# A change to a kernel

A Trainium2 kernel in Tile for eight cores. Each change is traced through the code before it is run; then its result is given, and at the end why.

## The inputs

From the reference program:

~~~python
kernel_name = 'mk_seq_postln_d1_jaxref_r8_dfd1be'
_drawn_inputs = setup_float32
def setup_float32(seed: int=0):
    np.random.seed(seed)
    _w = jnp.asarray
    def _L0_attn_setup():
        import jax, jax.numpy as jnp
        import numpy as np
        EPS = 1e-06
        def _rmsnorm(x, w):
            ms = jnp.mean(jnp.square(x), axis=-1, keepdims=True)
            return x * jax.lax.rsqrt(ms + EPS) * w
        key = jax.random.key(0)
        k1, k2, k3 = jax.random.split(key, 3)
        B, T, D = (4, 512, 128)
        d_inner = D
        x = jax.random.normal(k1, (B, T, D), dtype=jnp.float32)
        w_norm = jnp.ones((D,), dtype=jnp.float32)
        W_in = jax.random.normal(k2, (D, 3 * d_inner), dtype=jnp.float32) / np.sqrt(D)
        lambda_log = jnp.full((d_inner,), -0.5, dtype=jnp.float32)
        W_out = jax.random.normal(k3, (d_inner, D), dtype=jnp.float32) / np.sqrt(d_inner)
        return {'x': x, 'w_norm': w_norm, 'W_in': W_in, 'lambda_log': lambda_log, 'W_out': W_out}
    _L0_attn_in = _L0_attn_setup()
    def _L0_ffn_setup():
        import jax, jax.numpy as jnp
        import numpy as np
        HIDDEN = 128
        INTER = 256
        NUM_EXPERTS = 8
        TOPK = 2
        STD = 0.02
        key = jax.random.key(0)
        k1, k2, k3, k4 = jax.random.split(key, 4)
        return {'hidden_states': jax.random.normal(k1, (1, 256, HIDDEN), dtype=jnp.float32), 'w1': jax.random.normal(k2, (NUM_EXPERTS, 2 * INTER, HIDDEN), dtype=jnp.float32) * STD, 'w2': jax.random.normal(k3, (NUM_EXPERTS, HIDDEN, INTER), dtype=jnp.float32) * STD, 'router_w': jax.random.normal(k4, (NUM_EXPERTS, HIDDEN), dtype=jnp.float32) * STD}
    _L0_ffn_in = _L0_ffn_setup()
    _d = {'L0_attn_x': _L0_attn_in['x'], 'L0_attn_w_norm': _L0_attn_in['w_norm'], 'L0_attn_W_in': _L0_attn_in['W_in'], 'L0_attn_lambda_log': _L0_attn_in['lambda_log'], 'L0_attn_W_out': _L0_attn_in['W_out'], 'L0_ffn_w1': _L0_ffn_in['w1'], 'L0_ffn_w2': _L0_ffn_in['w2'], 'L0_ffn_router_w': _L0_ffn_in['router_w']}
    _x0 = _d['L0_attn_x']
    _d['L0_attn_x'] = jax.random.normal(jax.random.fold_in(jax.random.key(0), 1), (8, 1024, 128), dtype=_x0.dtype)
    del _x0
    return _d
def setup_float32(seed=0):
    import zlib
    import numpy as np
    out = dict(_drawn_inputs(seed))
    spreads = {'L0_attn_w_norm': (1.0, 0.6), 'L0_attn_lambda_log': (-0.5, 0.6)}
    factors = {'L0_ffn_w1': 8.0, 'L0_ffn_w2': 8.0, 'L0_ffn_router_w': 8.0}
    for name, (base, spread) in spreads.items():
        noise = np.random.default_rng([zlib.crc32(name.encode()), seed]).standard_normal(out[name].shape)
        drawn = base * np.exp(spread * noise) if base else spread * noise
        out[name] = jnp.asarray(drawn.astype(out[name].dtype))
    for name, factor in factors.items():
        out[name] = (out[name] * factor).astype(out[name].dtype)
    return out
def setup_inputs():
    return {k: jnp.asarray(v).astype(jnp.bfloat16) for k, v in setup_float32(0).items()}
~~~

## The kernel

This version passes the check below.

~~~python
import ml_dtypes
import numpy as np
import concourse.bass as bass
import concourse.tile as tile
from concourse import mybir
from concourse.libnrt import PhysicalAddress, get_dma_mask_from_physical, logical_to_physical_core_id
BF = mybir.dt.bfloat16
F32 = mybir.dt.float32
AF = mybir.ActivationFunctionType
OP = mybir.AluOpType
AX = mybir.AxisListType
ET = mybir.EngineType
NCH = 4
TC = 256
J = 2
P = 128
PRINT = True
PACE = 0.8
def input_shard_spec():
    return {"L0_attn_x": (("core_a", "core_b", "hbm"), None, None)}
def _route(arm, rank):
    node = getattr(arm.pa, "node_id", 0)
    tgt = int(logical_to_physical_core_id(arm.logical - rank, node))
    pa = PhysicalAddress.from_phys(tgt, node)
    return pa.pnc, pa.rid, get_dma_mask_from_physical(arm.pa.phys, tgt)
def _arrivals(arm):
    node = getattr(arm.pa, "node_id", 0)
    n = 0
    for r in range(1, 8):
        src = int(logical_to_physical_core_id(arm.logical + r, node))
        n += get_dma_mask_from_physical(src, arm.pa.phys).bit_count()
    return n
class Plan:
    OUT = {"PE": 0.20, "POOL": 0.08, "ACT": 0.13, "DVE": 0.12, "SP": 0.0}
    TICK = 3.41
    def __init__(self, banks):
        self.ops = []
        self.banks = banks
        self.ready = {}
    def op(self, alts, r=(), w=(), bank=None, due=None, cols=0, ext=0.0):
        self.ops.append(dict(alts=alts, r=list(r), w=list(w), bank=bank, due=due, cols=cols, ext=ext, i=len(self.ops)))
    def order(self):
        ops = self.ops
        writers, readers = {}, {}
        for o in ops:
            for v in o["w"]:
                writers.setdefault(v, []).append(o)
        for o in ops:
            o["pred"] = {}
            for v in o["r"]:
                assert v in writers or v in self.ready, v
                for p in writers.get(v, []):
                    if p is not o:
                        o["pred"][p["i"]] = p
                readers.setdefault(v, []).append(o)
            o["succ"] = []
        for o in ops:
            for p in o["pred"].values():
                p["succ"].append(o)
        indeg = {o["i"]: len(o["pred"]) for o in ops}
        topo = [o for o in ops if not indeg[o["i"]]]
        for o in topo:
            for q in o["succ"]:
                indeg[q["i"]] -= 1
                if not indeg[q["i"]]:
                    topo.append(q)
        assert len(topo) == len(ops)
        for o in reversed(topo):
            c = min(x[1] for x in o["alts"]) + o["ext"] + 0.13
            l = o["due"] if o["due"] is not None else 1e9
            for q in o["succ"]:
                l = min(l, q["lst"])
            o["lst"] = l - c
        holders = {}
        for o in ops:
            if o["bank"]:
                v = o["w"][0]
                holders[v] = dict(tag=o["bank"], left={q["i"] for q in readers.get(v, []) + writers[v]})
        freeat = {t: [0.0] * n for t, n in self.banks.items()}
        efree, fin, eng_of = {}, {}, {}
        todo = dict((o["i"], o) for o in ops)
        seq, ticks, warm = [], {}, {}
        def rate(t):
            k = int(t / self.TICK)
            if ticks.get(k - 1, 0) >= 3060:
                return 2.4 if ticks.get(k - 2, 0) < 3060 else 1.95
            return 1.2
        while todo:
            best = None
            for o in todo.values():
                if any(p in todo for p in o["pred"]):
                    continue
                if o["bank"] and not freeat[o["bank"]]:
                    continue
                base = max([self.ready.get(v, 0.0) for v in o["r"]] + [0.0])
                if o["bank"]:
                    base = max(base, min(freeat[o["bank"]]))
                for eng, cost, fn in o["alts"]:
                    t = base
                    for p in o["pred"]:
                        pe = eng_of[p]
                        lat = self.OUT[pe]
                        if pe == "PE" and eng == "PE":
                            lat = 0.0
                        elif eng == "PE":
                            lat = max(0.0, lat - 0.05)
                        t = max(t, fin[p] + lat)
                    t = max(t, efree.get(eng, 0.0))
                    k = (round(t / 0.08), o["lst"], o["i"])
                    if best is None or k < best[0]:
                        best = (k, o, eng, cost, fn, t)
            _, o, eng, cost, fn, t = best
            if eng == "PE":
                cost = o["cols"] / 1000.0 / rate(t)
                kk = int(t / self.TICK)
                ticks[kk] = ticks.get(kk, 0) + o["cols"]
            if o["bank"]:
                f = freeat[o["bank"]]
                f.remove(min(f))
            efree[eng] = t + cost
            fin[o["i"]] = t + cost + o["ext"]
            eng_of[o["i"]] = eng
            del todo[o["i"]]
            seq.append((t, fn, eng, cost, o))
            for v, h in holders.items():
                if o["i"] in h["left"]:
                    h["left"].discard(o["i"])
                    if not h["left"]:
                        freeat[h["tag"]].append(fin[o["i"]] + self.OUT[eng])
        return seq
def kernel(tc, ins, outs):
    nc = tc.nc
    V, S, G, T = nc.vector, nc.scalar, nc.gpsimd, nc.tensor
    out = outs[0]
    x = ins["L0_attn_x"][0]
    PSUM = bass.MemoryType.PSUM
    cnp = np.zeros((P, P + J * 136), dtype=np.float32)
    cnp[:, :P] = np.eye(P)
    cnp[0, P:] = np.tile(np.concatenate([np.zeros(P), np.arange(8) * -4e-6]), J)
    cst_d = nc.inline_tensor(cnp.astype(ml_dtypes.bfloat16), name="cst_c")
    with (
        tc.tile_pool(name="const", bufs=1) as cst,
        tc.tile_pool(name="keep", bufs=NCH) as kp,
        tc.tile_pool(name="work", bufs=3) as wk,
        tc.tile_pool(name="ring", bufs=6) as rg,
        tc.tile_pool(name="dr", bufs=NCH, space=bass.MemoryType.DRAM) as dr,
        tc.tile_pool(name="psg", bufs=2, space=PSUM) as psg,
        tc.tile_pool(name="psy", bufs=2, space=PSUM) as psy,
        tc.tile_pool(name="pso", bufs=2, space=PSUM) as pso,
        tc.tile_pool(name="psm", bufs=2, space=PSUM) as psm,
    ):
        xt = cst.tile([P, NCH, J, P], BF, name="xt")
        xv = x.rearrange("(c p j) d -> p c j d", c=NCH, p=P)
        cc_ = cst.tile([P, P + J * 136], BF, name="cc_")
        win = cst.tile([P, 384], BF, name="win")
        wn = cst.tile([P, 1], BF, name="wn")
        ll = cst.tile([P, 1], BF, name="ll")
        wout = cst.tile([P, P], BF, name="wout")
        rw = cst.tile([8, P], BF, name="rw")
        nc.sync.dma_start(xt[:, 0], xv[:, 0])
        nc.scalar.dma_start(cc_[:], cst_d[:, :])
        nc.sync.dma_start(win[:], ins["L0_attn_W_in"][:, :])
        nc.sync.dma_start(wn[:], ins["L0_attn_w_norm"].rearrange("(p o) -> p o", o=1))
        nc.sync.dma_start(xt[:, 1:], xv[:, 1:])
        nc.sync.dma_start(rw[:], ins["L0_ffn_router_w"][:, :])
        nc.sync.dma_start(ll[:], ins["L0_attn_lambda_log"].rearrange("(p o) -> p o", o=1))
        nc.sync.dma_start(wout[:], ins["L0_attn_W_out"][:, :])
        w1n = cst.tile([P, 8, 4, P], BF, name="w1n")
        w2n = cst.tile([P, 8, 256], BF, name="w2n")
        w1v = ins["L0_ffn_w1"].rearrange("e (b p) d -> p e b d", p=P)
        w2v = ins["L0_ffn_w2"].rearrange("e h i -> h e i")
        for q in range(4):
            nc.sync.dma_start(w1n[:, 2 * q : 2 * q + 2], w1v[:, 2 * q : 2 * q + 2])
            if q % 2 == 0:
                nc.sync.dma_start(w2n[:, 2 * q : 2 * q + 4], w2v[:, 2 * q : 2 * q + 4])
        eye = cc_[:, :P]
        recv = [cst.tile([P, 7, TC], BF, name=f"recv{c}") for c in range(NCH)]
        pools = {"g": psg, "y": psy, "m": psm, "o": pso}
        D = {}
        plan = Plan({"g": 2, "y": 2, "m": 2, "o": 2})
        plan.ready = dict(x0=2.4, eye=2.9, win=3.3, wn=3.4, x123=4.3, rw=4.4, ll=4.7, wout=5.0,
                          w1_0=6.6, w1_1=6.6, w1_2=8.8, w1_3=8.8, w1_4=10.3, w1_5=10.3, w1_6=12.4, w1_7=12.4,
                          w2_0=7.4, w2_1=7.4, w2_2=7.4, w2_3=7.4, w2_4=11.0, w2_5=11.0, w2_6=11.0, w2_7=11.0)
        xk = lambda c: "x0" if c == 0 else "x123"
        def kt(name, shape, dt, pool=None, **k):
            D[name] = (pool or cst).tile(shape, dt, name=name, **k)
            return D[name]
        def ps(name, shape, dt, tag):
            D[name] = pools[tag].tile(shape, dt, name="ps_" + tag, tag=tag)
            return D[name]
        def one(eng, cost, fn, **k):
            plan.op([(eng, cost, fn)], **k)
        def pe(cols, fn, **k):
            plan.op([("PE", cols / 1950.0, fn)], cols=cols, **k)
        ones = kt("ones", [1, P], BF)
        mhalf = kt("mhalf", [P, 8], F32)
        wins = kt("wins", [P, 384], BF)
        RX, RXl = kt("RX", [P, 136], BF), kt("RXl", [P, 8], BF)
        RH, RHl = kt("RH", [P, 136], BF), kt("RHl", [P, 8], BF)
        wnf, rj, rm, rc = kt("wnf", [P, 1], F32), kt("rj", [8, P], F32), kt("rm", [8, 1], F32), kt("rc", [8, P], F32)
        hl, lt, lq, rT = kt("hl", [8, 2, P], BF), kt("lt", [P, 1], F32), kt("lq", [P, 1], F32), kt("rT", [P, 16 + P], BF)
        WT = kt("WT", [P, 8, 768], BF)
        one("POOL", 0.14, lambda: G.memset(ones[:], 1.0), w=["ones"])
        one("POOL", 0.04, lambda: G.memset(mhalf[:], -0.5), w=["mhalf"])
        one("ACT", 1.3, lambda: S.preload_act_table(AF.Gelu), w=["tabg"])
        one("DVE", 0.07, lambda: V.tensor_scalar(wnf[:], wn[:], float(np.sqrt(P)), None, OP.mult), r=["wn"], w=["wnf"])
        one("DVE", 0.23, lambda: V.tensor_scalar(wins[:], win[:], wnf[:], None, OP.mult), r=["win", "wnf"], w=["wins"])
        plan.op([("DVE", 0.10, lambda: V.tensor_scalar(RX[:, :P], eye, 2.0, None, OP.mult)),
                 ("POOL", 0.49, lambda: G.tensor_scalar(RX[:, :P], eye, 2.0, None, OP.mult))], r=["eye"], w=["RX1"])
        one("ACT", 0.3, lambda: S.activation(rj[:], rw[:], AF.Copy, scale=1.0 / P, accum_out=rm[:]), r=["rw", "tabg"], w=["rm"])
        one("POOL", 0.57, lambda: G.tensor_scalar(rc[:], rw[:], rm[:], None, OP.subtract), r=["rw", "rm"], w=["rc"])
        one("POOL", 0.23, lambda: G.tensor_copy(hl[:, 0], rc[:]), r=["rc"], w=["hl0"])
        one("POOL", 0.38, lambda: G.tensor_tensor(hl[:, 1], rc[:], hl[:, 0], OP.subtract), r=["rc", "hl0"], w=["hl1"])
        one("ACT", 0.1, lambda: S.activation(lt[:], ll[:], AF.Tanh, scale=0.5), r=["ll", "tabg"], w=["lt"])
        one("DVE", 0.07, lambda: V.tensor_scalar(lq[:], lt[:], -0.125, -0.125, OP.mult, OP.add), r=["lt"], w=["lq"])
        one("DVE", 0.163, lambda: V.tensor_scalar(RH[:, :P], wout[:], lq[:], None, OP.mult), r=["wout", "lq"], w=["RH1"])
        def f():
            pt = ps("rwp", [P, 16 + P], BF, "m")
            for i in range(2):
                T.transpose(pt[:, i * 8 : i * 8 + 8], hl[:, i], cc_[:8, :8])
            T.transpose(pt[:, 16:], RH[:, :P], eye)
        pe(256, f, r=["hl0", "hl1", "RH1", "eye"], w=["rwp"], bank="m")
        one("DVE", 0.14, lambda: V.tensor_copy(rT[:], D["rwp"][:]), r=["rwp"], w=["rT"])
        plan.op([("DVE", 0.07, lambda: V.tensor_scalar(RX[:, P:], rT[:, 0:8], 2.0, None, OP.mult)),
                 ("POOL", 0.19, lambda: G.tensor_scalar(RX[:, P:], rT[:, 0:8], 2.0, None, OP.mult))], r=["rT"], w=["RX2"])
        plan.op([("DVE", 0.07, lambda: V.tensor_scalar(RXl[:], rT[:, 8:16], 2.0, None, OP.mult)),
                 ("POOL", 0.19, lambda: G.tensor_scalar(RXl[:], rT[:, 8:16], 2.0, None, OP.mult))], r=["rT"], w=["RXl"])
        def f():
            pw = ps("pw", [P, 8], F32, "m")
            T.matmul(pw[:], rT[:, 16:], rT[:, 0:8], start=True, stop=False)
            T.matmul(pw[:], rT[:, 16:], rT[:, 8:16], start=False, stop=True)
        pe(128, f, r=["rT"], w=["pw"], bank="m")
        one("DVE", 0.075, lambda: V.tensor_copy(RH[:, P:], D["pw"][:]), r=["pw"], w=["RH2"])
        one("DVE", 0.08, lambda: V.tensor_tensor(RHl[:], D["pw"][:], RH[:, P:], OP.subtract), r=["pw", "RH2"], w=["RHl"])
        def weights(e):
            k = f"wp{e}"
            def f():
                pw = ps(k, [P, 768], BF, "m")
                for b in range(4):
                    T.transpose(pw[:, b * P : (b + 1) * P], w1n[:, e, b], eye)
                for h in range(2):
                    T.transpose(pw[:, 512 + h * P : 512 + (h + 1) * P], w2n[:, e, h * P : (h + 1) * P], eye)
            pe(768, f, r=[f"w1_{e}", f"w2_{e}", "eye"], w=[k], bank="m")
            plan.op([("ACT", 0.69, lambda: S.copy(WT[:, e], D[k][:])),
                     ("DVE", 0.465, lambda: V.tensor_copy(WT[:, e], D[k][:]))], r=[k, "tabg"], w=[f"W{e}"])
        def w1T(e, gy, h):
            o = gy * 256 + h * P
            return WT[:, e, o : o + P]
        def w2T(e, h):
            return WT[:, e, 512 + h * P : 512 + (h + 1) * P]
        def stage_a(c):
            n = lambda s: f"{s}{c}"
            ss = kt(n("ss"), [P, J], F32)
            isq = kt(n("isq"), [P, J], F32)
            rstd = kt(n("rstd"), [P, J], F32)
            xn = kt(n("xn"), [P, J, P], BF)
            xnT, xT = kt(n("xnT"), [P, TC], BF), kt(n("xT"), [P, TC], BF)
            tg, gv = kt(n("tg"), [P, 2, TC], F32), kt(n("gv"), [P, TC], F32)
            aa, m1, un = kt(n("aa"), [P, TC], F32), kt(n("m1"), [P, TC], F32), kt(n("un"), [P, TC], F32)
            for j in range(J):
                xj = xt[:, c, j]
                sq = kt(n("sq") + str(j), [P, P], BF)
                plan.op([("DVE", 0.202, lambda j=j, xj=xj, sq=sq: V.scalar_tensor_tensor(
                             sq[:], xj, 1.0, xj, OP.mult, OP.mult, accum_out=ss[:, j : j + 1])),
                         ("ACT", 0.293, lambda j=j, xj=xj, sq=sq: S.activation(
                             sq[:], xj, AF.Square, accum_out=ss[:, j : j + 1]))], r=[xk(c), "tabg"] if c else [xk(c)], w=[n("ss") + str(j)])
            def f():
                G.tensor_scalar(isq[:], ss[:], P * 1e-6, None, OP.add)
                G.tensor_tensor(rstd[:], isq[:], mhalf[:, :J], OP.pow)
            one("POOL", 0.95, f, r=[n("ss") + "0", n("ss") + "1", "mhalf"], w=[n("rstd")])
            for j in range(J):
                plan.op([("DVE", 0.163, lambda j=j: V.tensor_scalar(xn[:, j], xt[:, c, j], rstd[:, j : j + 1], None, OP.mult)),
                         ("ACT", 0.29, lambda j=j: S.activation(xn[:, j], xt[:, c, j], AF.Copy, scale=rstd[:, j : j + 1]))],
                        r=[xk(c), n("rstd"), "tabg"], w=[n("xn") + str(j)])
            def f():
                pt = ps(n("pt"), [P, TC], BF, "m")
                for j in range(J):
                    T.transpose(pt[:, j * P : (j + 1) * P], xn[:, j], eye)
            pe(256, f, r=[n("xn") + "0", n("xn") + "1", "eye"], w=[n("pt")], bank="m")
            plan.op([("DVE", 0.198, lambda: V.tensor_copy(xnT[:], D[n("pt")][:])),
                     ("ACT", 0.264, lambda: S.copy(xnT[:], D[n("pt")][:]))], r=[n("pt"), "tabg"], w=[n("xnT")])
            def f():
                pt = ps(n("px_"), [P, TC], BF, "m")
                for j in range(J):
                    T.transpose(pt[:, j * P : (j + 1) * P], xt[:, c, j], eye)
            pe(256, f, r=[xk(c), "eye"], w=[n("px_")], bank="m")
            plan.op([("DVE", 0.198, lambda: V.tensor_copy(xT[:], D[n("px_")][:])),
                     ("ACT", 0.264, lambda: S.copy(xT[:], D[n("px_")][:]))], r=[n("px_"), "tabg"], w=[n("xT")])
            def mm(o, k, start, stop):
                T.matmul(o.rearrange("e (p j) -> e p j", j=J), wins[:, k * P : (k + 1) * P],
                         xnT[:].rearrange("d (j p) -> d p j", j=J), start=start, stop=stop)
            def f():
                pg = ps(n("pg_"), [P, 2, TC], F32, "g")
                mm(pg[:, 0], 0, True, False)
                mm(pg[:, 1], 1, False, True)
            pe(512, f, r=["wins", n("xnT")], w=[n("pg_")], bank="g")
            def f():
                mm(ps(n("pv_"), [P, TC], F32, "y")[:], 2, True, True)
            pe(256, f, r=["wins", n("xnT")], w=[n("pv_")], bank="y")
            one("ACT", 0.478, lambda: S.activation(tg[:], D[n("pg_")][:], AF.Tanh, scale=0.5), r=[n("pg_"), "tabg"], w=[n("tg")])
            one("ACT", 0.264, lambda: S.activation(gv[:], D[n("pv_")][:], AF.Gelu), r=[n("pv_"), "tabg"], w=[n("gv")])
            one("POOL", 0.363, lambda: G.tensor_scalar(aa[:], tg[:, 0], 0.5, 0.5, OP.mult, OP.add), r=[n("tg")], w=[n("aa")])
            one("DVE", 0.335, lambda: V.scalar_tensor_tensor(m1[:], tg[:, 1], 1.0, gv[:], OP.add, OP.mult), r=[n("tg"), n("gv")], w=[n("m1")])
            one("DVE", 0.335, lambda: V.scalar_tensor_tensor(un[:], tg[:, 0], -1.0, m1[:], OP.add, OP.mult), r=[n("tg"), n("m1")], w=[n("un")])
        def layer_norm(c, src, dst, k, due=None):
            n = lambda s: f"{s}{k}_{c}"
            bs, mv = kt(n("bs"), [P, J, 6], F32), kt(n("mv"), [P, J, 2], F32)
            isq, r, nm = kt(n("iv"), [P, J], F32), kt(n("r"), [P, J], F32), kt(n("nm"), [P, J], F32)
            def f():
                for j in range(J):
                    V.bn_stats(bs[:, j], D[src][:, j, :P])
                for j in range(J):
                    V.bn_aggr(mv[:, j], bs[:, j])
            one("DVE", 0.72, f, r=[src], w=[n("mv")])
            def f():
                G.tensor_scalar(isq[:], mv[:, :, 1], 1e-5, None, OP.add)
                G.tensor_tensor(r[:], isq[:], mhalf[:, :J], OP.pow)
            one("POOL", 0.95, f, r=[n("mv"), "mhalf"], w=[n("r")])
            one("DVE", 0.08, lambda: V.scalar_tensor_tensor(nm[:], mv[:, :, 0], -1.0, r[:], OP.mult, OP.mult), r=[n("mv"), n("r")], w=[n("nm")])
            for j in range(J):
                plan.op([("ACT", 0.344, lambda j=j: S.activation(dst[:, j], D[src][:, j, :P], AF.Identity,
                                                                scale=r[:, j : j + 1], bias=nm[:, j : j + 1])),
                         ("DVE", 0.319, lambda j=j: V.tensor_scalar(dst[:, j], D[src][:, j, :P], r[:, j : j + 1],
                                                                   nm[:, j : j + 1], OP.mult, OP.add))],
                        r=[src, n("r"), n("nm")], w=[n("y") + str(j)])
            return [n("y") + str(j) for j in range(J)], n("r"), r
        bc = lambda t: t.broadcast_to([P, J, 8])
        def stage_b(c):
            n = lambda s: f"{s}{c}"
            h, x1, x1T = kt(n("h"), [P, TC], BF), kt(n("x1"), [P, J, P], BF), kt(n("x1T"), [P, TC], BF)
            hp = 0.0 if c == 0 else D[f"h{c - 1}"][:, TC - 1 : TC]
            one("DVE", 0.64, lambda: V.tensor_tensor_scan(h[:], D[n("aa")][:], D[n("un")][:], hp, OP.mult, OP.add),
                r=[n("aa"), n("un")] + ([f"h{c - 1}"] if c else []), w=[n("h")])
            def f():
                pz = ps(n("pz"), [P, J, 136], F32, "m")
                T.matmul(pz[:].rearrange("p j n -> p (j n)"), ones[:], cc_[0:1, P:], start=True, stop=False)
                hv = h[:].rearrange("e (p j) -> e j p", j=J)
                for j in range(J):
                    xl = D[n("xT")][:, j * P : (j + 1) * P]
                    T.matmul(pz[:, j], xl, RX[:], start=False, stop=False)
                    T.matmul(pz[:, j, P:], xl, RXl[:], start=False, stop=False)
                for j in range(J):
                    T.matmul(pz[:, j], hv[:, j], RH[:], start=False, stop=False)
                    T.matmul(pz[:, j, P:], hv[:, j], RHl[:], start=False, stop=j == J - 1)
            pe(1072, f, r=["ones", "eye", n("xT"), "RX1", "RX2", "RXl", "RH1", "RH2", "RHl", n("h")], w=[n("pz")], bank="m")
            ys, rk, r1 = layer_norm(c, n("pz"), x1, "a")
            l, m8, z = kt(n("l"), [P, J, 8], F32), kt(n("m8"), [P, J, 8], F32), kt(n("z"), [P, J, 8], F32)
            one("DVE", 0.085, lambda: V.tensor_tensor(l[:], D[n("pz")][:, :, P:], bc(r1[:].unsqueeze(2)), OP.mult), r=[n("pz"), rk], w=[n("l")])
            def f():
                px = ps(n("px"), [P, TC], BF, "m")
                for j in range(J):
                    T.transpose(px[:, j * P : (j + 1) * P], x1[:, j], eye)
            pe(256, f, r=ys + ["eye"], w=[n("px")], bank="m")
            plan.op([("DVE", 0.198, lambda: V.tensor_copy(x1T[:], D[n("px")][:])),
                     ("ACT", 0.264, lambda: S.copy(x1T[:], D[n("px")][:]))], r=[n("px")], w=[n("x1T")])
            t3 = lambda s: kt(n(s), [P, J, 8], F32)
            th, sel, den, rden, ex, sx = t3("th"), t3("sel"), t3("den"), t3("rden"), t3("ex"), t3("sx")
            sme, rs = kt(n("sme"), [P, J], F32), kt(n("rs"), [P, J], F32)
            cw = kt(n("cw"), [P, 8, J], BF)
            d = lambda cost, fn, r, w: one("DVE", cost, fn, r=[n(q) for q in r], w=[n(w)])
            def f():
                for j in range(J):
                    V.max(m8[:, j], l[:, j])
            d(0.155, f, ["l"], "m8")
            d(0.085, lambda: V.tensor_tensor(z[:], l[:], bc(m8[:, :, 0:1]), OP.subtract), ["l", "m8"], "z")
            one("ACT", 0.107, lambda: S.activation(th[:], z[:], AF.Tanh, scale=0.5), r=[n("z"), "tabg"], w=[n("th")])
            plan.op([("DVE", 0.085, lambda: V.tensor_tensor(sel[:], l[:], bc(m8[:, :, 1:2]), OP.is_ge))], r=[n("l"), n("m8")], w=[n("sel")])
            d(0.077, lambda: V.tensor_scalar(den[:], th[:], -1.0, 1.0, OP.mult, OP.add), ["th"], "den")
            d(0.169, lambda: V.reciprocal(rden[:], den[:]), ["den"], "rden")
            d(0.085, lambda: V.scalar_tensor_tensor(ex[:], th[:], 1.0, rden[:], OP.add, OP.mult), ["th", "rden"], "ex")
            d(0.085, lambda: V.tensor_reduce(sme[:], ex[:], axis=AX.X, op=OP.add), ["ex"], "sme")
            d(0.081, lambda: V.reciprocal(rs[:], sme[:]), ["sme"], "rs")
            d(0.085, lambda: V.tensor_tensor(sx[:], sel[:], ex[:], OP.mult), ["sel", "ex"], "sx")
            d(0.085, lambda: V.tensor_tensor(cw[:].rearrange("p e j -> p j e"), sx[:], bc(rs[:].unsqueeze(2)), OP.mult), ["sx", "rs"], "cw")
            if c:
                ct, cbc = kt(n("ct"), [8 * J, P], BF), kt(n("cbc"), [P, 8, TC], BF)
                def f():
                    pc = ps(n("pc"), [8 * J, P], BF, "m")
                    T.transpose(pc[:], cw[:].rearrange("p e j -> p (e j)"), eye)
                pe(128, f, r=[n("cw"), "eye"], w=[n("pc")], bank="m")
                plan.op([("ACT", 0.16, lambda: S.copy(ct[:], D[n("pc")][:])),
                         ("DVE", 0.2, lambda: V.tensor_copy(ct[:], D[n("pc")][:]))], r=[n("pc")], w=[n("ct")])
                def f():
                    cd = dr.tile([8 * J, P], BF, name=n("cd"))
                    nc.sync.dma_start(cd[:], ct[:])
                    nc.sync.dma_start(cbc[:].rearrange("p e t -> p (e t)"),
                                      cd[:].rearrange("a b -> (a b)").partition_broadcast(P))
                one("SP", 0.5, f, r=[n("ct")], w=[n("cbc")], ext=5.5)
        left = {}
        first = {}
        def po_mm(c, j, lhsT, rhs):
            st = first.pop(c, False)
            left[c] -= 1
            T.matmul(D[f"po{c}"][:, j], lhsT, rhs, start=st, stop=left[c] == 0)
        def po_get(c):
            if f"po{c}" not in D:
                ps(f"po{c}", [P, J, P], F32, "o")
                first[c] = True
                left[c] = J + 8 * J * 2
        def unit(c, e):
            n = lambda s: f"{s}{c}_{e}"
            u = 8 * c + e
            due = PACE * u
            def f():
                cb = ps(n("cb"), [P, TC], F32, "m")
                for j in range(J):
                    T.matmul(cb[:, j * P : (j + 1) * P], D[f"cw{c}"][:, e, j : j + 1].broadcast_to([P, P]), eye,
                             start=j == 0, stop=j == J - 1)
            if c == 0:
                pe(256, f, r=[f"cw{c}", "eye"], w=[n("cb")], bank="m")
                def f():
                    V.tensor_tensor(kt(n("xs"), [P, TC], BF)[:], D[f"x1T{c}"][:], D[n("cb")][:], OP.mult)
                one("DVE", 0.335, f, r=[f"x1T{c}", n("cb")], w=[n("xs")])
            else:
                def fx(eng):
                    eng.tensor_tensor(kt(n("xs"), [P, TC], BF)[:], D[f"x1T{c}"][:], D[f"cbc{c}"][:, e], OP.mult)
                plan.op([("POOL", 0.625, lambda: fx(G)), ("DVE", 0.202, lambda: fx(V))], r=[f"x1T{c}", f"cbc{c}"], w=[n("xs")])
            def f():
                pg = ps(n("pg"), [P, 2, TC], F32, "g")
                for h in range(2):
                    T.matmul(pg[:, h], w1T(e, 0, h), D[f"x1T{c}"][:], start=h == 0, stop=h == 1)
            pe(512, f, r=[f"x1T{c}", f"W{e}"], w=[n("pg")], bank="g")
            one("ACT", 0.478, lambda: S.activation(kt(n("sg"), [P, 2, TC], BF)[:], D[n("pg")][:], AF.Silu), r=[n("pg"), "tabs"], w=[n("sg")])
            def f():
                py = ps(n("py"), [P, 2, TC], F32, "y")
                for h in range(2):
                    T.matmul(py[:, h], w1T(e, 1, h), D[n("xs")][:], start=h == 0, stop=h == 1)
            pe(512, f, r=[n("xs"), f"W{e}"], w=[n("py")], bank="y")
            one("DVE", 0.602, lambda: V.tensor_tensor(kt(n("gg"), [P, 2, TC], BF)[:], D[n("py")][:], D[n("sg")][:], OP.mult),
                r=[n("py"), n("sg")], w=[n("gg")])
            def f():
                for j in range(J):
                    for h in range(2):
                        po_mm(c, j, D[n("gg")][:, h, j * P : (j + 1) * P], w2T(e, h))
            pe(512, f, r=[n("gg"), f"W{e}", f"poz{c}"], w=[f"po{c}"], due=due)
        def unit0(c):
            def f():
                po_get(c)
                for j in range(J):
                    po_mm(c, j, D[f"x1T{c}"][:, j * P : (j + 1) * P], eye)
            pe(256, f, r=[f"x1T{c}", "eye"], w=[f"po{c}", f"poz{c}"], bank="o")
        def finish(c):
            ot = kt(f"ot{c}", [P, J, P], BF)
            ys, _, _ = layer_norm(c, f"po{c}", ot, "b")
            ov = out.rearrange("b (c p j) d -> c p b (j d)", c=NCH, p=P)[c]
            def f():
                for arm in tc.SwitchCoreId([ET.Pool, ET.SP], n=128):
                    rank = arm.logical % 8
                    if rank:
                        pid, rid, mask = _route(arm, rank)
                        cc.remote_dma(
                            recv[c][:, rank - 1], ot[:].rearrange("p j d -> p (j d)"),
                            remote_sem=cc.sems[c], pid=pid, routing_id=rid, dma_engine_mask=mask,
                        )
                    else:
                        if c == 0:
                            cc.wait_entry_barrier(synchronizes=[recv[c][:]])
                        cc.wait_inc(cc.sems[c], _arrivals(arm), acquire=[recv[c][:]])
                        nc.sync.dma_start(ov[:, 0], ot[:].rearrange("p j d -> p (j d)"))
                        nc.sync.dma_start(ov[:, 1:], recv[c][:])
            one("POOL", 0.8, f, r=ys, w=[f"sent{c}"], due=PACE * (8 * c + 12))
        for c in range(NCH):
            stage_a(c)
        plan.op([("ACT", 1.3, lambda: S.preload_act_table(AF.Silu))], r=[f"gv{c}" for c in range(NCH)], w=["tabs"])
        for e in range(8):
            weights(e)
        for c in range(NCH):
            stage_b(c)
        for c in range(NCH):
            unit0(c)
            for e in range(8):
                unit(c, e)
            finish(c)
        seq = plan.order()
        if PRINT:
            for t, fn, eng, cost, o in seq:
                print(f"PLAN {t + 8.55:8.3f} {eng:5s} {cost:6.3f} {o['lst']:8.2f} {o['w']}")
        with tc.collective(
            replica_groups=[list(range(8))], shared_outs=[r[:] for r in recv], sems=NCH
        ) as cc:
            with tc.manual_schedule(engines={ET.PE, ET.Activation, ET.DVE, ET.Pool}):
                for _, fn, _, _, _ in seq:
                    fn()
~~~

## The check

Each version is built for the chip and then run in the instruction-level simulator with its race detector on. The run must end, and the outputs must be finite and agree with the reference within bounds. A version can fail by a data race, a semaphore race, a deadlock, NaN or inf, wrong values, a read of memory that it has not written, or a refusal by the build. The simulator fills memory that was never written with NaN and refuses most reads of bytes that still belong to an earlier tile. Tile gives a tile its slot at its first write; tiles of one tag take their slots in the order in which the code first writes them, while other ready work may be reordered; a deadlock over slots is found when the kernel is built. The race detector takes semaphore waits and drains, with what follows from them, as order. Queue order serves between TensorE's matmuls and transposes, except in the row-tile case below; on another engine it does not order a compute instruction's write after an earlier compute instruction's read, whatever the distance. It also counts as data races, when nothing orders them, two engines on one PSUM bank and 32-partition quadrant, reads included; two matmuls from different row tiles of one tiling mode into one bank and quadrant; and two Pool instructions in which different Q7 cores both read or both write the same 16 partitions, the cores being counted from each operand's start partition. A wait on an engine's compute instruction covers its earlier compute instructions. Most reads of SBUF or PSUM bytes last written under another tensor's name are refused, padding included.

## Change 1, to the kernel above

~~~diff
--- before.py
+++ after.py
@@ -14,7 +14,9 @@
 TC = 256
 J = 2
 P = 128
-PRINT = True
+NCB = 4
+NWARM = 40
+VIA_ACT = ()
 PACE = 0.8
 def input_shard_spec():
     return {"L0_attn_x": (("core_a", "core_b", "hbm"), None, None)}
@@ -95,6 +97,7 @@
                 base = max([self.ready.get(v, 0.0) for v in o["r"]] + [0.0])
                 if o["bank"]:
                     base = max(base, min(freeat[o["bank"]]))
+                cand = []
                 for eng, cost, fn in o["alts"]:
                     t = base
                     for p in o["pred"]:
@@ -106,12 +109,15 @@
                             lat = max(0.0, lat - 0.05)
                         t = max(t, fin[p] + lat)
                     t = max(t, efree.get(eng, 0.0))
-                    k = (round(t / 0.08), o["lst"], o["i"])
-                    if best is None or k < best[0]:
-                        best = (k, o, eng, cost, fn, t)
+                    if eng == "PE":
+                        cost = o["cols"] / 1000.0 / rate(t)
+                    cand.append((t + cost, t, eng, cost, fn))
+                fi, t, eng, cost, fn = min(cand, key=lambda q: q[0])
+                k = (round(t / 0.08), o["lst"], o["i"])
+                if best is None or k < best[0]:
+                    best = (k, o, eng, cost, fn, t)
             _, o, eng, cost, fn, t = best
             if eng == "PE":
-                cost = o["cols"] / 1000.0 / rate(t)
                 kk = int(t / self.TICK)
                 ticks[kk] = ticks.get(kk, 0) + o["cols"]
             if o["bank"]:
@@ -134,9 +140,9 @@
     out = outs[0]
     x = ins["L0_attn_x"][0]
     PSUM = bass.MemoryType.PSUM
-    cnp = np.zeros((P, P + J * 136), dtype=np.float32)
+    cnp = np.zeros((P, P + J * 144), dtype=np.float32)
     cnp[:, :P] = np.eye(P)
-    cnp[0, P:] = np.tile(np.concatenate([np.zeros(P), np.arange(8) * -4e-6]), J)
+    cnp[0, P:] = np.tile(np.concatenate([np.zeros(P), np.arange(8) * -4e-6, np.zeros(8)]), J)
     cst_d = nc.inline_tensor(cnp.astype(ml_dtypes.bfloat16), name="cst_c")
     with (
         tc.tile_pool(name="const", bufs=1) as cst,
@@ -151,7 +157,7 @@
     ):
         xt = cst.tile([P, NCH, J, P], BF, name="xt")
         xv = x.rearrange("(c p j) d -> p c j d", c=NCH, p=P)
-        cc_ = cst.tile([P, P + J * 136], BF, name="cc_")
+        cc_ = cst.tile([P, P + J * 144], BF, name="cc_")
         win = cst.tile([P, 384], BF, name="win")
         wn = cst.tile([P, 1], BF, name="wn")
         ll = cst.tile([P, 1], BF, name="ll")
@@ -192,13 +198,13 @@
             plan.op([(eng, cost, fn)], **k)
         def pe(cols, fn, **k):
             plan.op([("PE", cols / 1950.0, fn)], cols=cols, **k)
-        ones = kt("ones", [1, P], BF)
+        ones = kt("ones", [P, P], BF)
         mhalf = kt("mhalf", [P, 8], F32)
         wins = kt("wins", [P, 384], BF)
-        RX, RXl = kt("RX", [P, 136], BF), kt("RXl", [P, 8], BF)
-        RH, RHl = kt("RH", [P, 136], BF), kt("RHl", [P, 8], BF)
-        wnf, rj, rm, rc = kt("wnf", [P, 1], F32), kt("rj", [8, P], F32), kt("rm", [8, 1], F32), kt("rc", [8, P], F32)
-        hl, lt, lq, rT = kt("hl", [8, 2, P], BF), kt("lt", [P, 1], F32), kt("lq", [P, 1], F32), kt("rT", [P, 16 + P], BF)
+        RX = kt("RX", [P, 144], BF)
+        RH = kt("RH", [P, 144], BF)
+        wnf, lt, lq = kt("wnf", [P, 1], F32), kt("lt", [P, 1], F32), kt("lq", [P, 1], F32)
+        rwT, rc, rhl, woT = kt("rwT", [P, 8], BF), kt("rc", [P, 8], F32), kt("rhl", [P, 2, 8], BF), kt("woT", [P, P], BF)
         WT = kt("WT", [P, 8, 768], BF)
         one("POOL", 0.14, lambda: G.memset(ones[:], 1.0), w=["ones"])
         one("POOL", 0.04, lambda: G.memset(mhalf[:], -0.5), w=["mhalf"])
@@ -207,31 +213,26 @@
         one("DVE", 0.23, lambda: V.tensor_scalar(wins[:], win[:], wnf[:], None, OP.mult), r=["win", "wnf"], w=["wins"])
         plan.op([("DVE", 0.10, lambda: V.tensor_scalar(RX[:, :P], eye, 2.0, None, OP.mult)),
                  ("POOL", 0.49, lambda: G.tensor_scalar(RX[:, :P], eye, 2.0, None, OP.mult))], r=["eye"], w=["RX1"])
-        one("ACT", 0.3, lambda: S.activation(rj[:], rw[:], AF.Copy, scale=1.0 / P, accum_out=rm[:]), r=["rw", "tabg"], w=["rm"])
-        one("POOL", 0.57, lambda: G.tensor_scalar(rc[:], rw[:], rm[:], None, OP.subtract), r=["rw", "rm"], w=["rc"])
-        one("POOL", 0.23, lambda: G.tensor_copy(hl[:, 0], rc[:]), r=["rc"], w=["hl0"])
-        one("POOL", 0.38, lambda: G.tensor_tensor(hl[:, 1], rc[:], hl[:, 0], OP.subtract), r=["rc", "hl0"], w=["hl1"])
         one("ACT", 0.1, lambda: S.activation(lt[:], ll[:], AF.Tanh, scale=0.5), r=["ll", "tabg"], w=["lt"])
         one("DVE", 0.07, lambda: V.tensor_scalar(lq[:], lt[:], -0.125, -0.125, OP.mult, OP.add), r=["lt"], w=["lq"])
         one("DVE", 0.163, lambda: V.tensor_scalar(RH[:, :P], wout[:], lq[:], None, OP.mult), r=["wout", "lq"], w=["RH1"])
-        def f():
-            pt = ps("rwp", [P, 16 + P], BF, "m")
-            for i in range(2):
-                T.transpose(pt[:, i * 8 : i * 8 + 8], hl[:, i], cc_[:8, :8])
-            T.transpose(pt[:, 16:], RH[:, :P], eye)
-        pe(256, f, r=["hl0", "hl1", "RH1", "eye"], w=["rwp"], bank="m")
-        one("DVE", 0.14, lambda: V.tensor_copy(rT[:], D["rwp"][:]), r=["rwp"], w=["rT"])
-        plan.op([("DVE", 0.07, lambda: V.tensor_scalar(RX[:, P:], rT[:, 0:8], 2.0, None, OP.mult)),
-                 ("POOL", 0.19, lambda: G.tensor_scalar(RX[:, P:], rT[:, 0:8], 2.0, None, OP.mult))], r=["rT"], w=["RX2"])
-        plan.op([("DVE", 0.07, lambda: V.tensor_scalar(RXl[:], rT[:, 8:16], 2.0, None, OP.mult)),
-                 ("POOL", 0.19, lambda: G.tensor_scalar(RXl[:], rT[:, 8:16], 2.0, None, OP.mult))], r=["rT"], w=["RXl"])
+        pe(64, lambda: T.transpose(ps("rwp", [P, 8], BF, "m")[:], rw[:], cc_[:8, :8]), r=["rw", "eye"], w=["rwp"], bank="m")
+        one("DVE", 0.07, lambda: V.tensor_copy(rwT[:], D["rwp"][:]), r=["rwp"], w=["rwT"])
+        pe(64, lambda: T.matmul(ps("rws", [P, 8], F32, "m")[:], ones[:], rwT[:], start=True, stop=True), r=["rwT", "ones"], w=["rws"], bank="m")
+        one("DVE", 0.08, lambda: V.scalar_tensor_tensor(rc[:], D["rws"][:], -1.0 / P, rwT[:], OP.mult, OP.add), r=["rws", "rwT"], w=["rc"])
+        one("DVE", 0.07, lambda: V.tensor_copy(rhl[:, 0], rc[:]), r=["rc"], w=["rhl0"])
+        one("DVE", 0.08, lambda: V.tensor_tensor(rhl[:, 1], rc[:], rhl[:, 0], OP.subtract), r=["rc", "rhl0"], w=["rhl"])
+        one("DVE", 0.07, lambda: V.tensor_scalar(RX[:, P:], rhl[:].rearrange("p a b -> p (a b)"), 2.0, None, OP.mult), r=["rhl", "rhl0"], w=["RX2"])
+        pe(128, lambda: T.transpose(ps("wop", [P, P], BF, "m")[:], RH[:, :P], eye), r=["RH1", "eye"], w=["wop"], bank="m")
+        plan.op([("DVE", 0.13, lambda: V.tensor_copy(woT[:], D["wop"][:])),
+                 ("ACT", 0.16, lambda: S.copy(woT[:], D["wop"][:]))], r=["wop", "tabg"], w=["woT"])
         def f():
             pw = ps("pw", [P, 8], F32, "m")
-            T.matmul(pw[:], rT[:, 16:], rT[:, 0:8], start=True, stop=False)
-            T.matmul(pw[:], rT[:, 16:], rT[:, 8:16], start=False, stop=True)
-        pe(128, f, r=["rT"], w=["pw"], bank="m")
-        one("DVE", 0.075, lambda: V.tensor_copy(RH[:, P:], D["pw"][:]), r=["pw"], w=["RH2"])
-        one("DVE", 0.08, lambda: V.tensor_tensor(RHl[:], D["pw"][:], RH[:, P:], OP.subtract), r=["pw", "RH2"], w=["RHl"])
+            T.matmul(pw[:], woT[:], rhl[:, 0], start=True, stop=False)
+            T.matmul(pw[:], woT[:], rhl[:, 1], start=False, stop=True)
+        pe(128, f, r=["woT", "rhl0", "rhl"], w=["pw"], bank="m")
+        one("DVE", 0.075, lambda: V.tensor_copy(RH[:, P : P + 8], D["pw"][:]), r=["pw"], w=["RH2"])
+        one("DVE", 0.08, lambda: V.tensor_tensor(RH[:, P + 8 :], D["pw"][:], RH[:, P : P + 8], OP.subtract), r=["pw", "RH2"], w=["RH3"])
         def weights(e):
             k = f"wp{e}"
             def f():
@@ -316,7 +317,11 @@
                 G.tensor_scalar(isq[:], mv[:, :, 1], 1e-5, None, OP.add)
                 G.tensor_tensor(r[:], isq[:], mhalf[:, :J], OP.pow)
             one("POOL", 0.95, f, r=[n("mv"), "mhalf"], w=[n("r")])
-            one("DVE", 0.08, lambda: V.scalar_tensor_tensor(nm[:], mv[:, :, 0], -1.0, r[:], OP.mult, OP.mult), r=[n("mv"), n("r")], w=[n("nm")])
+            def f():
+                G.tensor_scalar(nm[:], mv[:, :, 0], -1.0, None, OP.mult)
+                G.tensor_tensor(nm[:], nm[:], r[:], OP.mult)
+            plan.op([("DVE", 0.08, lambda: V.scalar_tensor_tensor(nm[:], mv[:, :, 0], -1.0, r[:], OP.mult, OP.mult)),
+                     ("POOL", 0.4, f)], r=[n("mv"), n("r")], w=[n("nm")])
             for j in range(J):
                 plan.op([("ACT", 0.344, lambda j=j: S.activation(dst[:, j], D[src][:, j, :P], AF.Identity,
                                                                 scale=r[:, j : j + 1], bias=nm[:, j : j + 1])),
@@ -332,20 +337,23 @@
             one("DVE", 0.64, lambda: V.tensor_tensor_scan(h[:], D[n("aa")][:], D[n("un")][:], hp, OP.mult, OP.add),
                 r=[n("aa"), n("un")] + ([f"h{c - 1}"] if c else []), w=[n("h")])
             def f():
-                pz = ps(n("pz"), [P, J, 136], F32, "m")
-                T.matmul(pz[:].rearrange("p j n -> p (j n)"), ones[:], cc_[0:1, P:], start=True, stop=False)
+                pz = ps(n("pz"), [P, J, 144], F32, "m")
+                T.matmul(pz[:].rearrange("p j n -> p (j n)"), ones[0:1, :], cc_[0:1, P:], start=True, stop=False)
+                for j in range(J):
+                    T.matmul(pz[:, j], D[n("xT")][:, j * P : (j + 1) * P], RX[:], start=False, stop=False)
+            pe(576, f, r=["ones", "eye", n("xT"), "RX1", "RX2", n("un")], w=[n("pz"), n("pzx")], bank="m")
+            def f():
                 hv = h[:].rearrange("e (p j) -> e j p", j=J)
                 for j in range(J):
-                    xl = D[n("xT")][:, j * P : (j + 1) * P]
-                    T.matmul(pz[:, j], xl, RX[:], start=False, stop=False)
-                    T.matmul(pz[:, j, P:], xl, RXl[:], start=False, stop=False)
-                for j in range(J):
-                    T.matmul(pz[:, j], hv[:, j], RH[:], start=False, stop=False)
-                    T.matmul(pz[:, j, P:], hv[:, j], RHl[:], start=False, stop=j == J - 1)
-            pe(1072, f, r=["ones", "eye", n("xT"), "RX1", "RX2", "RXl", "RH1", "RH2", "RHl", n("h")], w=[n("pz")], bank="m")
+                    T.matmul(D[n("pz")][:, j], hv[:, j], RH[:], start=False, stop=j == J - 1)
+            pe(288, f, r=[n("pzx"), "RH1", "RH2", "RH3", n("h")], w=[n("pz")])
             ys, rk, r1 = layer_norm(c, n("pz"), x1, "a")
             l, m8, z = kt(n("l"), [P, J, 8], F32), kt(n("m8"), [P, J, 8], F32), kt(n("z"), [P, J, 8], F32)
-            one("DVE", 0.085, lambda: V.tensor_tensor(l[:], D[n("pz")][:, :, P:], bc(r1[:].unsqueeze(2)), OP.mult), r=[n("pz"), rk], w=[n("l")])
+            la, lb = kt(n("la"), [P, J, 8], F32), kt(n("lb"), [P, J, 8], F32)
+            one("DVE", 0.085, lambda: V.tensor_copy(lb[:], D[n("pz")][:, :, P + 8 :]), r=[n("pz")], w=[n("lb")])
+            one("DVE", 0.085, lambda: V.tensor_tensor(la[:], D[n("pz")][:, :, P : P + 8], lb[:], OP.add), r=[n("pz"), n("lb")], w=[n("la")])
+            plan.op([("DVE", 0.085, lambda: V.tensor_tensor(l[:], la[:], bc(r1[:].unsqueeze(2)), OP.mult))] + ([
+                     ("POOL", 0.2, lambda: G.tensor_tensor(l[:], la[:], bc(r1[:].unsqueeze(2)), OP.mult))] if c else []), r=[n("la"), rk], w=[n("l")])
             def f():
                 px = ps(n("px"), [P, TC], BF, "m")
                 for j in range(J):
@@ -357,22 +365,26 @@
             th, sel, den, rden, ex, sx = t3("th"), t3("sel"), t3("den"), t3("rden"), t3("ex"), t3("sx")
             sme, rs = kt(n("sme"), [P, J], F32), kt(n("rs"), [P, J], F32)
             cw = kt(n("cw"), [P, 8, J], BF)
-            d = lambda cost, fn, r, w: one("DVE", cost, fn, r=[n(q) for q in r], w=[n(w)])
+            def d(cost, fn, r, w, pool=None):
+                plan.op([("DVE", cost, fn)] + ([("POOL", 0.2, pool)] if c and pool else []), r=[n(q) for q in r], w=[n(w)])
+            def tt(cost, out_, a, b, op, r, w):
+                d(cost, lambda: V.tensor_tensor(out_, a, b, op), r, w, lambda: G.tensor_tensor(out_, a, b, op))
             def f():
                 for j in range(J):
                     V.max(m8[:, j], l[:, j])
             d(0.155, f, ["l"], "m8")
-            d(0.085, lambda: V.tensor_tensor(z[:], l[:], bc(m8[:, :, 0:1]), OP.subtract), ["l", "m8"], "z")
+            tt(0.085, z[:], l[:], bc(m8[:, :, 0:1]), OP.subtract, ["l", "m8"], "z")
             one("ACT", 0.107, lambda: S.activation(th[:], z[:], AF.Tanh, scale=0.5), r=[n("z"), "tabg"], w=[n("th")])
-            plan.op([("DVE", 0.085, lambda: V.tensor_tensor(sel[:], l[:], bc(m8[:, :, 1:2]), OP.is_ge))], r=[n("l"), n("m8")], w=[n("sel")])
-            d(0.077, lambda: V.tensor_scalar(den[:], th[:], -1.0, 1.0, OP.mult, OP.add), ["th"], "den")
+            tt(0.085, sel[:], l[:], bc(m8[:, :, 1:2]), OP.is_ge, ["l", "m8"], "sel")
+            d(0.077, lambda: V.tensor_scalar(den[:], th[:], -1.0, 1.0, OP.mult, OP.add), ["th"], "den",
+              lambda: G.tensor_scalar(den[:], th[:], -1.0, 1.0, OP.mult, OP.add))
             d(0.169, lambda: V.reciprocal(rden[:], den[:]), ["den"], "rden")
             d(0.085, lambda: V.scalar_tensor_tensor(ex[:], th[:], 1.0, rden[:], OP.add, OP.mult), ["th", "rden"], "ex")
             d(0.085, lambda: V.tensor_reduce(sme[:], ex[:], axis=AX.X, op=OP.add), ["ex"], "sme")
             d(0.081, lambda: V.reciprocal(rs[:], sme[:]), ["sme"], "rs")
-            d(0.085, lambda: V.tensor_tensor(sx[:], sel[:], ex[:], OP.mult), ["sel", "ex"], "sx")
-            d(0.085, lambda: V.tensor_tensor(cw[:].rearrange("p e j -> p j e"), sx[:], bc(rs[:].unsqueeze(2)), OP.mult), ["sx", "rs"], "cw")
-            if c:
+            tt(0.085, sx[:], sel[:], ex[:], OP.mult, ["sel", "ex"], "sx")
+            tt(0.085, cw[:].rearrange("p e j -> p j e"), sx[:], bc(rs[:].unsqueeze(2)), OP.mult, ["sx", "rs"], "cw")
+            if True:
                 ct, cbc = kt(n("ct"), [8 * J, P], BF), kt(n("cbc"), [P, 8, TC], BF)
                 def f():
                     pc = ps(n("pc"), [8 * J, P], BF, "m")
@@ -406,7 +418,7 @@
                 for j in range(J):
                     T.matmul(cb[:, j * P : (j + 1) * P], D[f"cw{c}"][:, e, j : j + 1].broadcast_to([P, P]), eye,
                              start=j == 0, stop=j == J - 1)
-            if c == 0:
+            if c == 0 and e < NCB:
                 pe(256, f, r=[f"cw{c}", "eye"], w=[n("cb")], bank="m")
                 def f():
                     V.tensor_tensor(kt(n("xs"), [P, TC], BF)[:], D[f"x1T{c}"][:], D[n("cb")][:], OP.mult)
@@ -426,8 +438,14 @@
                 for h in range(2):
                     T.matmul(py[:, h], w1T(e, 1, h), D[n("xs")][:], start=h == 0, stop=h == 1)
             pe(512, f, r=[n("xs"), f"W{e}"], w=[n("py")], bank="y")
-            one("DVE", 0.602, lambda: V.tensor_tensor(kt(n("gg"), [P, 2, TC], BF)[:], D[n("py")][:], D[n("sg")][:], OP.mult),
-                r=[n("py"), n("sg")], w=[n("gg")])
+            if u in VIA_ACT:
+                one("ACT", 0.478, lambda: S.copy(kt(n("yb"), [P, 2, TC], BF)[:], D[n("py")][:]), r=[n("py")], w=[n("yb")])
+                plan.op([("POOL", 1.17, lambda: G.tensor_tensor(kt(n("gg"), [P, 2, TC], BF)[:], D[n("yb")][:], D[n("sg")][:], OP.mult)),
+                         ("DVE", 0.335, lambda: V.tensor_tensor(kt(n("gg"), [P, 2, TC], BF)[:], D[n("yb")][:], D[n("sg")][:], OP.mult))],
+                        r=[n("yb"), n("sg")], w=[n("gg")])
+            else:
+                one("DVE", 0.602, lambda: V.tensor_tensor(kt(n("gg"), [P, 2, TC], BF)[:], D[n("py")][:], D[n("sg")][:], OP.mult),
+                    r=[n("py"), n("sg")], w=[n("gg")])
             def f():
                 for j in range(J):
                     for h in range(2):
@@ -471,10 +489,18 @@
             for e in range(8):
                 unit(c, e)
             finish(c)
+        def warm(k):
+            def f():
+                if k == 0:
+                    ps("warm", [P, 2 * P], F32, "o")
+                T.matmul(D["warm"][:, :P], eye, eye, start=True, stop=True)
+                T.matmul(D["warm"][:, P:], eye, eye, start=True, stop=True)
+            pe(256, f, r=["eye"] + ([f"warm{k - 1}"] if k else []), w=[f"warm{k}"] if k else ["warm", "warm0"],
+               bank="o" if k == 0 else None, due=200.0)
+        for k in range(NWARM):
+            warm(k)
+        plan.op([("DVE", 0.1, lambda: V.tensor_copy(kt("wsink", [P, 1], F32)[:], D["warm"][:, 0:1]))], r=["warm", f"warm{NWARM - 1}"], w=["wsink"], due=200.0)
         seq = plan.order()
-        if PRINT:
-            for t, fn, eng, cost, o in seq:
-                print(f"PLAN {t + 8.55:8.3f} {eng:5s} {cost:6.3f} {o['lst']:8.2f} {o['w']}")
         with tc.collective(
             replica_groups=[list(range(8))], shared_outs=[r[:] for r in recv], sems=NCH
         ) as cc:
~~~

### Trace

1. The hunks, in order.
- Constants: `PRINT` goes; `NCB = 4`, `NWARM = 40`, `VIA_ACT = ()` come.
- Planner: each op now takes its earliest-finishing alternative (`cand`, `min`), with PE cost computed there.
- `cnp`, `cc_`: J*136 becomes J*144, and 8 zeros follow each bias.
- Tiles: `ones` [P,P], `RX`/`RH` [P,144]; `rwT, rc, rhl, woT` replace `rj, rm, hl, rT, RXl, RHl`.
- Router preparation: transpose and column sum on PE, through four tiles of tag "m".
- `layer_norm`: `nm` gains a Pool form.
- `stage_b`: `pz` [P,J,144], two PE ops; new `la`, `lb`; Pool forms of small ops for c ≥ 1; `cbc` also for c = 0.
- `unit`: the `cb` path only for c = 0, e < 4; a `VIA_ACT` branch.
- `warm`: 40 PE ops in one "o" tile, then `wsink`. Printing is removed.

2. Planner. `cand` holds (finish, t, eng, cost, fn); `fi, t, eng, cost, fn = min(cand, key=lambda q: q[0])` unpacks five, and `best` unpacks six as before. `cost` for PE is set before being stored, so deleting the later line loses nothing. An op is still taken only when `not any(p in todo for p in o["pred"])`, so emission respects the named dependencies.

3. Constant row. Width is 128 + 2*144 = 416 in `cnp` and in `cc_`. Each tile of the row is 128 + 8 + 8 = 144, two of them 288, equal to `cc_[0:1, P:]`. The output `pz` flattened is 288 fp32 = 1152 bytes, inside one 2 KiB bank.

4. Router preparation: are the values the same? `rwp` [P,8] BF takes the transpose of `rw` [8,P] with an 8x8 identity: dtype equals the input's, and eight 2-byte columns form aligned pairs. `rws = ones.T @ rwT` has K = 128 and gives the sum over d in every partition. `rc = rws*(-1/P) + rwT` is the centred router. It has one PSUM input, legal on DVE. `rhl[:,0]` is the bf16 head, `rhl[:,1]` the remainder; `RX[:, P:]` receives 16 columns, head then tail, doubled, as `RX2`/`RXl` did. `woT` is the transpose of `RH[:, :P]`, so `pw = woT.T @ (head + tail)`, the earlier product. `RH[:, P:P+8]` and `RH[:, P+8:]` get head and tail. Every one of the 144 columns of `RX` (`RX1`, `RX2`) and `RH` (`RH1`, `RH2`, `RH3`) is written, and the `pz` ops list these names. Same arithmetic up to fp32 rounding.

5. `pz` accumulation. The first matmul has start=True over all 288 columns, K = 1 from `ones[0:1, :]`; PSUM rules: it clears the bank's bits and sets them on these columns. Then j = 0 and j = 1 add 144 columns each from `RX`. The second op adds `RH` for j = 0, 1 with stop at j = 1. Could another start land in this bank between the two ops? The tile holds its bank until its last user, and two live tiles never share a bank. Row tiles: K = 1 and K = 128 are different tiling modes, and PE runs matmuls in program order.

6. Does any reader see a half-finished `pz`? Readers of `pz` name it, and both ops write it, so `pred` contains both; the second also reads `pzx`. Emission is therefore op 1, op 2, readers, and Tile's own tracking follows.

7. Can the split make the planner run out of "m" slots (two)? Op 1 holds one while op 2 waits for `h` and `RH3`. `h` needs DVE work on `aa`, `un` and, for c ≥ 1, the previous chunk's `h`, and op 1 itself lists `un`. `RH3` needs "m" tiles `wop` and `pw`. If `pz0` and `pz1` both opened before `pw`, `best` would be None. By `ready`: `wout` at 5.0, so `RH1` near 5.2, `wop` and `woT` by about 5.8, `pw` allocated near 6. `un0` needs x0 at 2.4, squares, 0.95 of Pool, normalise, transpose, copy, matmul, 0.478 tanh, gelu and two 0.335 products: near 7; `un1` starts from 4.3 and ends later still. The two pz tiles come after `pw`. For c = 1 and 2 open together, `h1` needs `h0`, needing `un0`, whose tiles are earlier. The margin is a microsecond of modelled time, not a proof, but holds.

8. `l`. `lb` copies the tail from PSUM, then `la` adds head (PSUM) and `lb` (SBUF): one PSUM input, where with two the chip would read the second as zeros. The bias sits in the head columns. `l = la*r1`. Values agree with before.

9. Pool forms: any PSUM operand? `nm` reads `mv`, `r`; `l` reads `la`, `r1`; `z`, `sel` read `l`, `m8`; `den` reads `th`; `sx`, `cw` read SBUF tiles. None is in PSUM. All start at partition 0 with 128 partitions, so each Q7 core keeps its own 16. The pair writing `nm` and then using it in place is a same-engine dependency on one tile, which Tile semaphores. `OP.is_ge` on Pool: the Trainium skill does not say which comparison ops Pool accepts; the old line offered only DVE. With DVE busy on 0.6 products, Pool may be chosen for c ≥ 1. This stays an open build question.

10. `cbc0`. `cw0` feeds `pc`, `ct`, then `cd` in DRAM, then the broadcast. Layout e*2+j by p matches `cbc[:, e, t]` with t = j*128+p, as `x1T` is laid out. `dr` is a DRAM pool with `bufs=NCH`, and each c makes one `cd` tile under its own name. Units e = 0..3 use `cb`; e = 4..7 read `cbc0`, listed in `r`.

11. Warm. k = 0 allocates "o" and writes both halves; k = 1..39 read the previous name; `wsink` reads `warm` and `warm39`. Each matmul has start=True: bits cleared, data overwritten, column 0 always written. The bank is freed only after `wsink`; `po0` takes the other slot, and `po1` is emitted only once a slot returns. Slot waits thus point backwards in emission order: no cycle. `wsink` against PE on that bank is ordered by its dependency.

12. SBUF: constants about 45 KB, stage_a 33 KB, stage_b 28 KB with cbc, 32 units of 2560 bytes 82 KB, finish 3 KB: about 191 KB of 213 KB. Ample.

13. `VIA_ACT` is empty, so that branch never runs. `d` and `tt` capture parameters, not loop names, so the lambdas bind properly.

14. Weighing: no race, unwritten read or value error was met. Ranked risks are a build refusal of `is_ge` on Pool, then a planner stall over "m" slots. The riskiest new access is the second `pz` op onto an open accumulation, closed by `r=[n("pzx"), ...]` and the tile's hold on its bank. The forecast is a pass.

Verdict before the run: it passes the check (chance of passing: 71 in 100).

### Result

The version was refused by the build.

~~~text
AssertionError: tensor_tensor on nc.gpsimd: is_ge with in0 dt.float32, in1 dt.float32 and out dt.float32 has no Pool-engine datapath: with a floating-point out the Pool engine runs only pow, or add, subtract and mult on floating-point inputs (neuron-cc: NCC_IBIR766 "the Pool engine only supports pow/add/subtract/mult for float TensorTensor", or NCC_IXCG966 / NCC_IXCG083 when in0 is a 32- or 64-bit integer); use nc.vector.tensor_tensor
~~~

## Trying a fix

Steps 9 and 14 left this open: `OP.is_ge` on Pool. The message's `is_ge` with float32 in0, in1 and out is the `sel` line, whose `tt` call also hands `G.tensor_tensor` to the planner for c ≥ 1. The float Pool form takes only pow, add, subtract and mult. The repair gives `sel` its DVE form alone; the other `tt` calls use subtract or mult.

~~~diff
--- before.py
+++ after.py
@@ -376,5 +376,5 @@
             tt(0.085, z[:], l[:], bc(m8[:, :, 0:1]), OP.subtract, ["l", "m8"], "z")
             one("ACT", 0.107, lambda: S.activation(th[:], z[:], AF.Tanh, scale=0.5), r=[n("z"), "tabg"], w=[n("th")])
-            tt(0.085, sel[:], l[:], bc(m8[:, :, 1:2]), OP.is_ge, ["l", "m8"], "sel")
+            d(0.085, lambda: V.tensor_tensor(sel[:], l[:], bc(m8[:, :, 1:2]), OP.is_ge), ["l", "m8"], "sel")
             d(0.077, lambda: V.tensor_scalar(den[:], th[:], -1.0, 1.0, OP.mult, OP.add), ["th"], "den",
               lambda: G.tensor_scalar(den[:], th[:], -1.0, 1.0, OP.mult, OP.add))
~~~

With no `pool` argument, `d` offers DVE only, as the kernel did before the change, so no `is_ge` reaches Pool. The remaining Pool `tensor_tensor` forms use subtract, mult, add and pow. The refusal shows that `plan.order()` had finished, but moving `sel` shifts the modelled order. What it may have hidden is a slot deadlock, a bank conflict between the `warm` matmuls and other work, or a race in the two-part `pz`; none is evident from the code. Chance of passing: 77 in 100.

The patched version passed the check.

The run confirms that the build accepts `sel` on DVE and that nothing else fails the check; the patched version was not run on a chip. The patch cures the fault and gives up only the Pool form of `sel` for c = 1, 2, 3. The forecast's "subtract, mult, add and pow" is off by one: no printed Pool `tensor_tensor` uses add, only `tensor_scalar` does. No other printed place needs mending.

## Why change 1 failed

The build's message gives the rule: Pool has no datapath for a comparison in a `tensor_tensor` with floating-point output. Before change 1, the `plan.op` for `sel` listed DVE alone, so the planner had no Pool form to choose. The refusal shows that at least one `sel` was placed on Pool, since only the chosen `fn` is called; which c it was is not printed.

On a chip. The build refuses this version, so no program exists and nothing reaches a chip.

The trace in hindsight. Step 9 reached the exact operator and stopped at "This stays an open build question". Step 14 ranked it the first risk and still forecast a pass.

The printed code carried a warning. The passing kernel offered DVE alone for `sel`, and its Pool float `tensor_tensor` calls use only `OP.subtract`, `OP.pow` and, through `fx(G)`, `OP.mult`. The `tt` helper sent four ops through one generic Pool form, three of them `subtract` or `mult` and one a comparison. That points at the odd one without proving the refusal.

Step 7's trace of the "m" slots is an estimate from planned times. The patched version keeps those lines and passed the check, so step 14's second risk, the planner stall, did not occur there.

To carry over. When a change gives a `tensor_tensor` a Pool alternative through a shared helper, check each operator and dtype passed through it against what Pool's `tensor_tensor` runs: with floating-point inputs and output, `pow`, `add`, `subtract` and `mult`, so a `tensor_tensor` with a comparison such as `is_ge` stays on DVE.
